# A change to a kernel

A Trainium2 kernel in Tile for eight cores. Each change is traced through the code before it is run; then its result is given, and at the end why.

## The inputs

From the reference program:

~~~python
kernel_name = 'mk_flamingo_gated_d1_seqx_r8_20ba4e'
~~~

The reference program's inputs, by name, type and shape, before any split over the cores:

~~~text
x: bfloat16 [1, 1024, 128]
ctx_768: bfloat16 [1, 6404, 96]
g_xattn: bfloat16 [1]
g_ffn: bfloat16 [1]
L0_xattn_Wq: bfloat16 [128, 128]
L0_xattn_bq: bfloat16 [128]
L0_xattn_Wk: bfloat16 [96, 128]
L0_xattn_bk: bfloat16 [128]
L0_xattn_Wv: bfloat16 [96, 128]
L0_xattn_bv: bfloat16 [128]
L0_ffn_W1: bfloat16 [8, 128, 512]
L0_ffn_b1: bfloat16 [8, 512]
L0_ffn_W2: bfloat16 [8, 512, 128]
L0_ffn_b2: bfloat16 [8, 128]
L0_ffn_Wr: bfloat16 [128, 8]
L0_ffn_br: bfloat16 [8]
~~~

## The kernel

This version passes the check below.

~~~python
from concourse import bass, mybir
from concourse.masks import make_identity
F32 = mybir.dt.float32
BF16 = mybir.dt.bfloat16
I32 = mybir.dt.int32
L_MIN, L_MAX = 1e-15, 1e15
ACT = mybir.ActivationFunctionType
ALU = mybir.AluOpType
AX = mybir.AxisListType
ET = mybir.EngineType
def input_shard_spec():
    return {"x": (None, ("core_a", "core_b", "hbm"), None)}
def kernel(tc, ins, outs):
    nc = tc.nc
    x, ctx = ins["x"], ins["ctx_768"]
    out = outs[0]
    D, T, E, H = 128, 96, 8, 512
    sizes = [4, 8, 4, 8, 8, 8, 8, 3]
    first = [sum(sizes[:g]) for g in range(len(sizes))]
    SH, SH0 = 4, 16
    shared = (3, 4, 5, 6)
    groups = [list(range(4 * g, 4 * g + 4)) for g in range(4)]
    groups += [[SH0 + 4 * r + 2 * k + c for r in range(4 * h, 4 * h + 4) for c in range(2)] for h in range(2) for k in range(2)]
    groups += [[48, 49, 50]]
    G = len(groups)
    scale = 128.0 ** -0.5
    act, dve, pe, pool, sp = nc.scalar, nc.vector, nc.tensor, nc.gpsimd, nc.sync
    with tc.sbuf_pool(name="sb", bufs=1) as sb, tc.psum_pool(name="P", bufs=1) as P:
        halves = [sb.tile([128, 4, 128], BF16, name="every%d" % h) for h in range(2)]
        ctxT_sh = [sb.tile([T, 8, 2, 128], BF16, name="ctxT_sh%d" % k) for k in range(2)]
        cc_ctx = tc.collective(replica_groups=[list(range(8))], shared_outs=[t[:] for t in ctxT_sh + halves], sems=4)
        cc = cc_ctx.__enter__()
        cnt = [0]
        def bank(b, shape, dt, n="t"):
            cnt[0] += 1
            nm = "%s_%d" % (n, cnt[0])
            return P.tile(shape, dt, offset=2048 * b, name=nm, tag=nm)
        def S(shape, dt, n):
            return sb.tile(shape, dt, name=n, tag=n)
        with tc.manual_schedule(engines={ET.PE, ET.Activation, ET.DVE, ET.Pool, ET.SP}):
            x_bf = S([128, D], BF16, "x_bf")
            wq = S([128, 128], BF16, "wq")
            wk = S([96, 128], BF16, "wk")
            bq = S([128, 1], BF16, "bq")
            wv = S([98, 129], BF16, "wv")
            gg = S([128, 2], BF16, "gg")
            w1 = S([128, E, H], BF16, "w1")
            w2 = S([128, E, 4 * 128], BF16, "w2")
            warm = S([128, 512], BF16, "warm")
            dve.memset(warm[:], 0.0)
            dve.memset(wv[:, 128:129], 0.0)
            dve.memset(wv[96:98, 0:128], 0.0)
            dve.memset(wv[96:98, 128:129], 1.0)
            dve.memset(wv[96:97, 128:129], 0.0)
            c_view = ctx[0, 0:6400, :].rearrange("(p n) d -> p (n d)", p=128)
            c_nat = {}
            def c_nat_tile(g):
                n = min(50, first[g] + sizes[g]) - first[g]
                if g not in c_nat:
                    c_nat[g] = S([128, n * T], BF16, "c_nat%d" % g)
                return c_nat[g]
            def load_ctx(g):
                t = c_nat_tile(g)
                sp.dma_start(out=t[:], in_=c_view[:, first[g] * T:first[g] * T + t.shape[1]])
            act.preload_act_table_set("natural_log_exp_and_others")
            pid = act.partition_id()
            own = S([128, 2, 2 * T], BF16, "own")
            act.dma_start(out=own[:].rearrange("p k f -> p (k f)"), in_=c_view[:, bass.ds(pid * (SH * T) + SH0 * T, SH * T)])
            sp.dma_start(out=x_bf[:], in_=x[0])
            sp.dma_start(out=wq[:], in_=ins["L0_xattn_Wq"][:, :])
            sp.dma_start(out=wk[:], in_=ins["L0_xattn_Wk"][:, :])
            for g in (0, 1, 2, 7, 3):
                load_ctx(g)
            made = {}
            ones_b = S([128, 128], BF16, "ones_b")
            pool.memset(ones_b[:], 1.0)
            rtp = S([128, 128], BF16, "rtp")
            pool.memset(rtp[:], 0.0)
            b1T = S([128, 4, 2], F32, "b1T")
            yo = S([128, D], BF16, "yo")
            def S2(shape, dt, n):
                if n not in made:
                    made[n] = S(shape, dt, n)
                return made[n]
            pool.dma_start(out=bq[:], in_=ins["L0_xattn_bq"].rearrange("(p o) -> p o", o=1))
            id_b = S([128, 128], BF16, "id_b")
            make_identity(nc, id_b[:])
            c_aug = [S([128, n, T + 2], BF16, "c_aug%d" % g) for g, n in enumerate(sizes)]
            pool.memset(c_aug[7][:, 2, :], 0.0)
            pool.memset(c_aug[7][0:4, 2, T:T + 2], 1.0)
            pool.dma_start(out=c_aug[7][0:4, 2, 0:T], in_=ctx[0, 6400:6404, :])
            wr = S([128, 8], BF16, "wr")
            br = S([128, 8], BF16, "br")
            b1 = S([128, H], BF16, "b1")
            dve.memset(b1[:], 0.0)
            b2 = S([128, 128], BF16, "b2")
            dve.memset(b2[:], 0.0)
            pool.dma_start(out=wr[:], in_=ins["L0_ffn_Wr"][:, :])
            pool.dma_start(out=b1[0:8, :], in_=ins["L0_ffn_b1"][:, :])
            eps = S([128, 1], F32, "eps")
            dve.memset(eps[:], 1e-5)
            thv = S([98, 1], F32, "thv")
            dve.memset(thv[:], 1.0)
            for g in range(8):
                n = min(sizes[g], 50 - first[g])
                dve.memset(c_aug[g][:, 0:n, T:T + 2], 1.0)
            def warmup(b, k, n=512):
                t = bank(b, [128, 512], F32, "warm")
                for _ in range(k):
                    pe.matmul(t[:, 0:n], warm[:, 0:128], warm[:, 0:n], start=True, stop=True)
            def mean_of(src, tag, p):
                st = S([p, 6], F32, "st" + tag)
                dve.bn_stats(st[:], src)
                mv = S([p, 2], F32, "mv" + tag)
                dve.bn_aggr(mv[:], st[:])
                return mv
            flat = [t[:].rearrange("p r c k -> p (r c k)") for t in ctxT_sh]
            ctxT = [flat[g % 2][:, (g - 4) // 2 * 1024:(g - 4) // 2 * 1024 + 1024] if 4 <= g < 8 else S([96, len(groups[g]) * 128], BF16, "ctxT%d" % g)[:] for g in range(G)]
            send = [S([T, 2, 128], BF16, "send%d" % k) for k in range(2)]
            def home(n):
                k = max(k for k in range(8) if first[k] <= n)
                return k, n - first[k]
            def transp(g, b, copy, part=slice(0, 4)):
                p = bank(b, [96, 4, 128], BF16, "pt")
                ns = groups[g][part]
                for i, n in enumerate(ns):
                    k, j = home(n)
                    src = c_aug[7][:, 2, 0:T] if n == 50 else c_nat[k][:, j * T:(j + 1) * T]
                    pe.transpose(p[:, i, :], src, id_b[:])
                i = 128 * (part.start or 0)
                copy(ctxT[g][:, i:i + 128 * len(ns)], p[:, 0:len(ns), :].rearrange("p n k -> p (n k)"))
            def values(g, i):
                k, j = home(groups[g][i])
                return c_aug[k][:, j, :]
            mv1 = mean_of(x_bf[:], "1", 128)
            rs1 = S([128, 1], F32, "rs1")
            act.activation(rs1[:], mv1[:, 1:2], ACT.Ln, bias=eps[:])
            act.activation(rs1[:], rs1[:], ACT.Exp, scale=-0.5)
            warmup(2, 5)
            pw = bank(4, [128, 128], BF16)
            pe.transpose(pw[:], wq[:], id_b[:])
            wqT = S([128, 128], BF16, "wqT")
            dve.tensor_copy(wqT[:], pw[:])
            pw2 = bank(5, [128, 96], BF16)
            pe.transpose(pw2[:], wk[:], id_b[0:96, 0:96])
            wkT = S([128, 96], BF16, "wkT")
            dve.tensor_copy(wkT[:], pw2[:])
            warmup(7, 3, 128)
            xn = S([128, D], BF16, "xn")
            dve.tensor_scalar(xn[:], x_bf[:], mv1[:, 0:1], rs1[:], op0=ALU.subtract, op1=ALU.mult)
            pa = bank(4, [128, 96], F32)
            pe.matmul(pa[:], wqT[:], wkT[:], start=True, stop=True)
            am = S([128, 96], BF16, "am")
            act.activation(am[:], pa[:], ACT.Copy, scale=scale)
            def send_own(k):
                p = bank(3 - k, [T, 2, 128], BF16, "psend")
                for n in range(2):
                    pe.transpose(p[:, n, :], own[:, k, n * T:(n + 1) * T], id_b[:])
                dve.tensor_copy(send[k][:], p[:])
                inc = cc.remote_dma_broadcast_einops(ctxT_sh[k][:], send[k][:], remote_sem=cc.sems[2 + k], repeat="R p c f -> S p R c f")
                cc.wait_inc(cc.sems[2 + k], inc, acquire=[ctxT_sh[k][:]])
            def aug(g, eng=dve):
                n = min(sizes[g], 50 - first[g])
                eng.tensor_copy(c_aug[g][:, 0:n, 0:T], c_nat[g][:].rearrange("p (n d) -> p n d", d=T))
            send_own(0)
            px = bank(6, [128, 128], BF16)
            pe.transpose(px[:], xn[:], id_b[:])
            xnT = S([128, 128], BF16, "xnT")
            act.copy(xnT[:].rearrange("d (b a) -> d b a", b=8), px[:].rearrange("d (a b) -> d b a", b=8))
            send_own(1)
            pc = bank(5, [96, 1], F32)
            pe.matmul(pc[:], wkT[:], bq[:], start=True, stop=True)
            cb = S([96, 1], F32, "cb")
            act.activation(cb[:], pc[:], ACT.Copy, scale=scale)
            transp(0, 0, act.copy, slice(0, 2))
            pq = bank(6, [96, 128], F32)
            pe.matmul(pq[:], am[:], xnT[:], start=True, stop=True)
            qp = S([96, 128], BF16, "qp")
            dve.tensor_scalar(qp[:], pq[:], cb[:], None, op0=ALU.add)
            for g in shared[1:]:
                pool.memset(c_nat_tile(g)[0:1, 0:1], 0.0)
                load_ctx(g)
            sp.dma_start(out=wv[0:96, 0:128], in_=ins["L0_xattn_Wv"][:, :])
            sp.dma_start(out=wv[96:97, 0:128], in_=ins["L0_xattn_bv"].rearrange("(o d) -> o d", o=1))
            x_p = S([128, D], BF16, "x_p")
            sp.dma_start(out=x_p[:], in_=x[0].rearrange("(a b) d -> b a d", b=8))
            for h in range(2):
                e = slice(4 * h, 4 * h + 4)
                sp.dma_start(out=w1[:, e, :], in_=ins["L0_ffn_W1"][e].rearrange("e d h -> d e h"))
            for h in range(2):
                e = slice(4 * h, 4 * h + 4)
                sp.dma_start(out=w2[:, e, :], in_=ins["L0_ffn_W2"][e].rearrange("e (p c) d -> p e (c d)", c=4))
            aug(0, pool)
            aug(1, pool)
            pool.dma_start(out=gg[:, 0:1], in_=ins["g_xattn"].rearrange("(o d) -> o d", o=1).to_broadcast((128, 1)))
            pool.dma_start(out=gg[:, 1:2], in_=ins["g_ffn"].rearrange("(o d) -> o d", o=1).to_broadcast((128, 1)))
            pool.dma_start(out=br[:], in_=ins["L0_ffn_br"].rearrange("(o d) -> o d", o=1).to_broadcast((128, 8)))
            pool.dma_start(out=b2[0:8, :], in_=ins["L0_ffn_b2"][:, :])
            aug(3, pool)
            aug(7, pool)
            transp(0, 1, act.copy, slice(2, 4))
            transp(1, 7, dve.tensor_copy)
            o = bank(6, [98, 128], F32, "o")
            pts = [S([128, len(c), 128], BF16, "pts%d" % g) for g, c in enumerate(groups)]
            def pv(g):
                for n in range(len(groups[g])):
                    pe.matmul(o[:], values(g, n), pts[g][:, n, :], start=(g == 0 and n == 0), stop=(g == G - 1 and n == len(groups[g]) - 1))
            th = S([128, 2], F32, "th")
            sbank = [2, 3, 4, 5, 2, 4, 0, 2, 4]
            def scores(g):
                m = len(groups[g])
                ps = bank(sbank[g], [128, 8 if m > 4 else 4, 128], F32, "ps")
                for n in range(m):
                    pe.matmul(ps[:, n, :], ctxT[g][:, n * 128:(n + 1) * 128], qp[:], start=True, stop=True)
                act.activation(pts[g][:], ps[:, 0:m, :], ACT.Exp)
            for g in range(G - 1):
                scores(g)
                if g < 3:
                    transp((2, 3, 8)[g], (0, 1, 7)[g], dve.tensor_copy)
                if 3 <= g < 7:
                    aug((2, 4, 5, 6)[g - 3])
                if g == G - 2:
                    scores(G - 1)
                if g > 1:
                    pv(g - 2)
                if g == 6:
                    wv_c = S([98, 130], BF16, "wv_c")
                    mv_w = mean_of(wv[:, 0:128], "w", 98)
                    dve.tensor_scalar(wv_c[:, 0:128], wv[:, 0:128], mv_w[:, 0:1], None, op0=ALU.subtract)
                    dve.tensor_copy(wv_c[:, 128:129], wv[:, 128:129])
                    dve.tensor_copy(wv_c[:, 129:130], mv_w[:, 0:1])
                    mv_x = mean_of(x_p[:], "x", 128)
                    x_c = S([128, D], F32, "x_c")
                    dve.tensor_scalar(x_c[:], x_p[:], mv_x[:, 0:1], None, op0=ALU.subtract)
                    act.activation(th[:], gg[:], ACT.Exp, scale=2.0)
                    dve.tensor_scalar(th[:], th[:], 1.0, None, op0=ALU.add)
                    dve.reciprocal(th[:], th[:])
                    dve.tensor_scalar(th[:], th[:], -2.0, 1.0, op0=ALU.mult, op1=ALU.add)
                    dve.tensor_copy(thv[0:97], th[0:97, 0:1])
                    wr_f = S([128, 8], F32, "wr_f")
                    dve.tensor_copy(wr_f[:], wr[:])
                    br_f = S([128, 8], F32, "br_f")
                    dve.tensor_copy(br_f[:], br[:])
                    id_f = S([128, 128], F32, "id_f")
                    dve.tensor_copy(id_f[:], id_b[:])
            pv(G - 3)
            pv(G - 2)
            pv(G - 1)
            def finish(o, check):
                yb = [None] * 8
                hb = [None] * 8
                hbank = [2, 3, 4, 5, 0, 1, 2, 4]
                ybank = [6, 7]
                order = [0, 1, 2, 3, 6, 7, 4, 5]
                def prefill_h(e):
                    hb[e] = bank(hbank[e], [128, 4, 128], F32, "h")
                    for c in range(4):
                        pe.matmul(hb[e][:, c, :], b1[:, c::4], id_b[:, e:e + 1].to_broadcast((128, 128)), start=(c == 0), stop=False)
                def prefill_h5(k, b):
                    h5[k] = bank(b, [128, 2, 128], F32, "h")
                    for c in range(2):
                        pe.matmul(h5[k][:, c, :], b1[:, 2 * k + c::4], id_b[:, 5:6].to_broadcast((128, 128)), start=(c == 0), stop=False)
                oT = S2([98, 128], BF16, "oT")
                dve.tensor_scalar(oT[:], o[:], thv[:], None, op0=ALU.mult)
                flag = None
                if check:
                    lc = S([98, 128], F32, "lc")
                    nbad = S([98, 1], F32, "nbad")
                    dve.tensor_scalar(lc[96:98, :], o[96:98, :], L_MIN, L_MAX, op0=ALU.max, op1=ALU.min)
                prefill_h(4)
                h5 = [None, None]
                prefill_h5(0, 1)
                pat = bank(7, [128, 130], F32)
                pe.matmul(pat[:], oT[:], wv_c[:], start=True, stop=True)
                x2c = S2([128, D], F32, "x2c")
                dve.scalar_tensor_tensor(x2c[:], x_c[:], pat[:, 128:129], pat[:, 0:128], op0=ALU.mult, op1=ALU.add)
                eps_l = S2([128, 1], F32, "eps_l")
                dve.tensor_scalar(eps_l[:], pat[:, 128:129], pat[:, 128:129], 1e-5, op0=ALU.mult, op1=ALU.mult)
                rc = S2([128, 1], F32, "rc")
                dve.reciprocal(rc[:], pat[:, 128:129])
                m2 = S2([128, 1], F32, "m2")
                dve.scalar_tensor_tensor(m2[:], pat[:, 129:130], rc[:], mv_x[:, 0:1], op0=ALU.mult, op1=ALU.add)
                sq = S2([128, D], F32, "sq")
                ss = S2([128, 1], F32, "ss")
                act.activation(sq[:], x2c[:], ACT.Square, accum_out=ss[:])
                rs2 = S2([128, 1], F32, "rs2")
                act.activation(rs2[:], ss[:], ACT.Ln, scale=1.0 / 128, bias=eps_l[:])
                prefill_h(0)
                prefill_h(1)
                if check:
                    pb = bank(4, [128, 4, 128], BF16)
                    for c in range(4):
                        pe.transpose(pb[:, c, :], b1[:, c::4], id_b[:])
                px2 = bank(5, [128, 128], F32)
                pe.transpose(px2[:], x2c[:], id_f[:])
                x2T = S2([128, 128], F32, "x2T")
                act.activation(rs2[:], rs2[:], ACT.Exp, scale=-0.5)
                act.copy(x2T[:], px2[:])
                if check:
                    dve.scalar_tensor_tensor(lc[96:98, :], lc[96:98, :], 1.0, o[96:98, :], op0=ALU.mult, op1=ALU.not_equal, accum_out=nbad[96:98, :])
                    dve.tensor_copy(b1T[:], pb[:, :, 6:8])
                xn2 = S2([128, D], BF16, "xn2")
                dve.tensor_scalar(xn2[:], x2c[:], rs2[:], None, op0=ALU.mult)
                x2 = S2([128, D], F32, "x2")
                dve.tensor_scalar(x2[:], x2c[:], rc[:], m2[:], op0=ALU.mult, op1=ALU.add)
                prefill_h(2)
                px3 = bank(6, [128, 128], BF16)
                pe.transpose(px3[:], xn2[:], id_b[:])
                plg = bank(7, [128, 8], F32)
                pe.matmul(plg[:], x2T[:], wr_f[:], start=True, stop=True)
                prefill_h(3)
                if check:
                    _, flag = nc.values_load_multi_w_load_instructions(nbad[96:97, 0:1].bitcast(I32), engines=(ET.PE, ET.Activation, ET.DVE), skip_runtime_bounds_check_because="any nonzero bit pattern takes the branch")
                    flag = flag[0]
                xT = S2([128, 128], BF16, "xT")
                dve.tensor_copy(xT[:], px3[:])
                lgs = S2([128, 8], F32, "lgs")
                dve.scalar_tensor_tensor(lgs[:], plg[:], rs2[:], br_f[:], op0=ALU.mult, op1=ALU.add)
                top = S2([128, 8], F32, "top")
                dve.max(top[:], lgs[:])
                lgm = S2([128, 8], F32, "lgm")
                dve.tensor_scalar(lgm[:], lgs[:], top[:, 0:1], None, op0=ALU.subtract)
                hs = [S2([128, 4, 128], BF16, "hs%d" % e) for e in range(E)]
                def l1(e):
                    if e == 7:
                        prefill_h(e)
                    if e == 6:
                        hb[e] = bank(hbank[e], [128, 4, 128], F32, "h")
                    for c in range(4):
                        pe.matmul(hb[e][:, c, :], w1[:, e, c::4], xT[:], start=(e == 6), stop=(c == 3 or e == 6))
                def relu(e, eng, c=slice(0, 4)):
                    if eng is act:
                        act.activation(hs[e][:, c, :], hb[e][:, c, :], ACT.Relu)
                    else:
                        dve.tensor_scalar(hs[e][:, c, :], hb[e][:, c, :], 0.0, None, op0=ALU.max)
                def relu_b(e, eng, cs):
                    for c in cs:
                        b = b1T[:, c, e - 6:e - 5]
                        if eng is act:
                            act.activation(hs[e][:, c, :], hb[e][:, c, :], ACT.Relu, bias=b)
                        else:
                            dve.tensor_scalar(hs[e][:, c, :], hb[e][:, c, :], b, 0.0, op0=ALU.add, op1=ALU.max)
                rt = S2([128, 8], F32, "rt")
                sm = S2([128, 1], F32, "sm")
                ya = S2([128, D], F32, "ya")
                def l2(e):
                    yb[e] = bank({5: 3, 4: 2}.get(e, ybank[order.index(e) % 2]), [128, 128], F32, "y")
                    for c in range(4):
                        pe.matmul(yb[e][:], hs[e][:, c, :], w2[:, e, c * 128:(c + 1) * 128], start=(c == 0), stop=(c == 3))
                def comb(e, dst, add):
                    dve.scalar_tensor_tensor(dst[:], yb[e][:], rt[:, e:e + 1], add[:], op0=ALU.mult, op1=ALU.add)
                l1(0)
                relu(0, act)
                act.activation(lgm[:], lgm[:], ACT.Exp)
                l1(1)
                relu(1, act)
                l1(2)
                relu(2, dve)
                dve.scalar_tensor_tensor(rt[:], lgs[:], top[:, 1:2], lgm[:], op0=ALU.is_ge, op1=ALU.mult, accum_out=sm[:])
                dve.reciprocal(sm[:], sm[:])
                dve.tensor_scalar(rt[:], rt[:], sm[:], th[:, 1:2], op0=ALU.mult, op1=ALU.mult)
                (pool if check else dve).tensor_copy(rtp[:, 0:8], rt[:])
                l1(3)
                relu(3, act)
                l2(0)
                comb(0, ya, x2)
                l1(6)
                relu_b(6, act, range(4))
                l2(1)
                comb(1, ya, ya)
                l1(7)
                relu(7, act)
                prt = bank(3, [128, 128], BF16)
                pe.transpose(prt[:], rtp[:], id_b[:])
                rtT = S2([128, 128], BF16, "rtT")
                dve.tensor_copy(rtT[:], prt[:])
                l2(2)
                comb(2, ya, ya)
                l1(4)
                relu(4, act)
                pb2 = bank(3, [128, 128], F32)
                pe.matmul(pb2[:], rtT[:], b2[:], start=True, stop=True)
                dve.tensor_add(ya[:], ya[:], pb2[:])
                l2(3)
                comb(3, ya, ya)
                prefill_h5(1, 5)
                for k in range(2):
                    for c in range(2):
                        pe.matmul(h5[k][:, c, :], w1[:, 5, 2 * k + c::4], xT[:], start=False, stop=(c == 1))
                act.activation(hs[5][:, 0:2, :], h5[0][:], ACT.Relu)
                act.activation(hs[5][:, 2:4, :], h5[1][:], ACT.Relu)
                l2(6)
                comb(6, ya, ya)
                l2(7)
                comb(7, ya, ya)
                l2(4)
                comb(4, ya, ya)
                l2(5)
                comb(5, yo, ya)
                return flag
            flag = finish(o, True)
            with tc.If(flag != 0):
                mx = S([128, G], F32, "mx")
                for g in range(G):
                    nk = len(groups[g]) * 128 if g < G - 1 else 260
                    p = bank(2 * (g % 2), [128, 1024], F32, "S")
                    for c in range(0, nk, 512):
                        d = min(c + 512, nk)
                        pe.matmul(p[:, c:d], qp[:], ctxT[g][:, c:d], start=True, stop=True)
                    dve.reduce_max(mx[:, g:g + 1], p[:, 0:nk], axis=AX.X)
                negm = S([128, 1], F32, "negm")
                dve.tensor_reduce(negm[:], mx[:], axis=AX.X, op=ALU.max, negate=True)
                dm = S([128, 128], BF16, "dm")
                dve.tensor_scalar(dm[:], id_b[:], negm[:], None, op0=ALU.mult)
                o2 = bank(6, [98, 128], F32, "o")
                for g in range(G):
                    p = bank(2 * (g % 2), [128, 8, 128], F32, "ps")
                    for n in range(len(groups[g])):
                        pe.matmul(p[:, n, :], ones_b[:], dm[:], start=True, stop=False)
                        pe.matmul(p[:, n, :], ctxT[g][:, n * 128:(n + 1) * 128], qp[:], start=False, stop=True)
                    act.activation(pts[g][:], p[:, 0:len(groups[g]), :], ACT.Exp)
                    for n in range(len(groups[g])):
                        pe.matmul(o2[:], values(g, n), pts[g][:, n, :], start=(g == 0 and n == 0), stop=(g == G - 1 and n == len(groups[g]) - 1))
                finish(o2, False)
        incs = [
            cc.remote_dma_broadcast_einops(halves[h][:], yo[64 * h:64 * h + 64, :], remote_sem=cc.sems[h], repeat="R (b a) f -> S (R a) b f", sizes={"a": 16})
            for h in range(2)
        ]
        for h in range(2):
            cc.wait_inc(cc.sems[h], incs[h], acquire=[halves[h][:]])
        cc_ctx.__exit__(None, None, None)
        rows = out[0].rearrange("(p b) d -> p b d", b=8)
        for h in range(2):
            sp.dma_start(out=rows[:, 4 * h:4 * h + 4, :], in_=halves[h][:])
~~~

## The check

Each version is built for the chip and then run in the instruction-level simulator with its race detector on. The run must end, and the outputs must be finite and agree with the reference within bounds. A version can fail by a data race, a semaphore race, a deadlock, NaN or inf, wrong values, a read of memory that it has not written, or a refusal by the build. The simulator fills memory that was never written with NaN and refuses most reads of bytes that still belong to an earlier tile. Tile gives a tile its slot at its first write; tiles of one tag take their slots in the order in which the code first writes them, while other ready work may be reordered; a deadlock over slots is found when the kernel is built.

## Change 1, to the kernel above

~~~diff
--- before.py
+++ after.py
@@ -295,31 +295,28 @@
                 pe.transpose(px2[:], x2c[:], id_f[:])
                 x2T = S2([128, 128], F32, "x2T")
                 act.activation(rs2[:], rs2[:], ACT.Exp, scale=-0.5)
-                act.copy(x2T[:], px2[:])
-                if check:
-                    dve.scalar_tensor_tensor(lc[96:98, :], lc[96:98, :], 1.0, o[96:98, :], op0=ALU.mult, op1=ALU.not_equal, accum_out=nbad[96:98, :])
-                    dve.tensor_copy(b1T[:], pb[:, :, 6:8])
+                dve.tensor_copy(x2T[:], px2[:])
                 xn2 = S2([128, D], BF16, "xn2")
                 dve.tensor_scalar(xn2[:], x2c[:], rs2[:], None, op0=ALU.mult)
-                x2 = S2([128, D], F32, "x2")
-                dve.tensor_scalar(x2[:], x2c[:], rc[:], m2[:], op0=ALU.mult, op1=ALU.add)
                 prefill_h(2)
+                plg = bank(7, [128, 8], F32)
+                pe.matmul(plg[:], x2T[:], wr_f[:], start=True, stop=True)
                 px3 = bank(6, [128, 128], BF16)
                 pe.transpose(px3[:], xn2[:], id_b[:])
-                plg = bank(7, [128, 8], F32)
-                pe.matmul(plg[:], x2T[:], wr_f[:], start=True, stop=True)
                 prefill_h(3)
-                if check:
-                    _, flag = nc.values_load_multi_w_load_instructions(nbad[96:97, 0:1].bitcast(I32), engines=(ET.PE, ET.Activation, ET.DVE), skip_runtime_bounds_check_because="any nonzero bit pattern takes the branch")
-                    flag = flag[0]
+                lgs = S2([128, 8], F32, "lgs")
+                dve.scalar_tensor_tensor(lgs[:], plg[:], rs2[:], br_f[:], op0=ALU.mult, op1=ALU.add)
                 xT = S2([128, 128], BF16, "xT")
                 dve.tensor_copy(xT[:], px3[:])
-                lgs = S2([128, 8], F32, "lgs")
-                dve.scalar_tensor_tensor(lgs[:], plg[:], rs2[:], br_f[:], op0=ALU.mult, op1=ALU.add)
                 top = S2([128, 8], F32, "top")
                 dve.max(top[:], lgs[:])
                 lgm = S2([128, 8], F32, "lgm")
                 dve.tensor_scalar(lgm[:], lgs[:], top[:, 0:1], None, op0=ALU.subtract)
+                x2 = S2([128, D], F32, "x2")
+                dve.tensor_scalar(x2[:], x2c[:], rc[:], m2[:], op0=ALU.mult, op1=ALU.add)
+                if check:
+                    dve.scalar_tensor_tensor(lc[96:98, :], lc[96:98, :], 1.0, o[96:98, :], op0=ALU.mult, op1=ALU.not_equal, accum_out=nbad[96:98, :])
+                    dve.tensor_copy(b1T[:], pb[:, :, 6:8])
                 hs = [S2([128, 4, 128], BF16, "hs%d" % e) for e in range(E)]
                 def l1(e):
                     if e == 7:
@@ -343,44 +340,45 @@
                 rt = S2([128, 8], F32, "rt")
                 sm = S2([128, 1], F32, "sm")
                 ya = S2([128, D], F32, "ya")
+                yb_acc = S2([128, D], F32, "yb")
                 def l2(e):
                     yb[e] = bank({5: 3, 4: 2}.get(e, ybank[order.index(e) % 2]), [128, 128], F32, "y")
                     for c in range(4):
                         pe.matmul(yb[e][:], hs[e][:, c, :], w2[:, e, c * 128:(c + 1) * 128], start=(c == 0), stop=(c == 3))
                 def comb(e, dst, add):
                     dve.scalar_tensor_tensor(dst[:], yb[e][:], rt[:, e:e + 1], add[:], op0=ALU.mult, op1=ALU.add)
+                act.activation(lgm[:], lgm[:], ACT.Exp)
                 l1(0)
                 relu(0, act)
-                act.activation(lgm[:], lgm[:], ACT.Exp)
-                l1(1)
-                relu(1, act)
-                l1(2)
-                relu(2, dve)
                 dve.scalar_tensor_tensor(rt[:], lgs[:], top[:, 1:2], lgm[:], op0=ALU.is_ge, op1=ALU.mult, accum_out=sm[:])
                 dve.reciprocal(sm[:], sm[:])
                 dve.tensor_scalar(rt[:], rt[:], sm[:], th[:, 1:2], op0=ALU.mult, op1=ALU.mult)
                 (pool if check else dve).tensor_copy(rtp[:, 0:8], rt[:])
+                l1(1)
+                relu(1, act)
+                l1(2)
+                relu(2, act)
                 l1(3)
-                relu(3, act)
                 l2(0)
                 comb(0, ya, x2)
+                relu(3, dve)
                 l1(6)
                 relu_b(6, act, range(4))
                 l2(1)
-                comb(1, ya, ya)
-                l1(7)
-                relu(7, act)
+                dve.tensor_scalar(yb_acc[:], yb[1][:], rt[:, 1:2], None, op0=ALU.mult)
                 prt = bank(3, [128, 128], BF16)
                 pe.transpose(prt[:], rtp[:], id_b[:])
                 rtT = S2([128, 128], BF16, "rtT")
                 dve.tensor_copy(rtT[:], prt[:])
+                l1(7)
+                relu(7, act)
                 l2(2)
                 comb(2, ya, ya)
+                pb2 = bank(3, [128, 128], F32)
+                pe.matmul(pb2[:], rtT[:], b2[:], start=True, stop=True)
+                dve.tensor_add(yb_acc[:], yb_acc[:], pb2[:])
                 l1(4)
                 relu(4, act)
-                pb2 = bank(3, [128, 128], F32)
-                pe.matmul(pb2[:], rtT[:], b2[:], start=True, stop=True)
-                dve.tensor_add(ya[:], ya[:], pb2[:])
                 l2(3)
                 comb(3, ya, ya)
                 prefill_h5(1, 5)
@@ -390,13 +388,17 @@
                 act.activation(hs[5][:, 0:2, :], h5[0][:], ACT.Relu)
                 act.activation(hs[5][:, 2:4, :], h5[1][:], ACT.Relu)
                 l2(6)
-                comb(6, ya, ya)
+                comb(6, yb_acc, yb_acc)
                 l2(7)
                 comb(7, ya, ya)
                 l2(4)
-                comb(4, ya, ya)
+                comb(4, yb_acc, yb_acc)
                 l2(5)
-                comb(5, yo, ya)
+                comb(5, ya, ya)
+                dve.tensor_add(yo[:], ya[:], yb_acc[:])
+                if check:
+                    _, flag = nc.values_load_multi_w_load_instructions(nbad[96:97, 0:1].bitcast(I32), engines=(ET.PE, ET.Activation, ET.DVE), skip_runtime_bounds_check_because="any nonzero bit pattern takes the branch")
+                    flag = flag[0]
                 return flag
             flag = finish(o, True)
             with tc.If(flag != 0):
~~~

### Trace

1. The hunks, in the diff's order.
   - Hunk 1a: the `x2T` copy moves from `act` to `dve`.
   - Hunk 1b: the check block (the final `lc`/`nbad` operation that reads `o[96:98, :]` in bank 6, and the `b1T` copy that reads `pb` in bank 4) moves from before `xn2` to after `lgm`.
   - Hunk 1c: `x2` moves after `lgm`. `plg` (bank 7) now precedes `px3` (bank 6) on PE, and `lgs` precedes `xT` on DVE.
   - Hunk 1d: the flag load leaves this place and reappears at the end of `finish`.
   - Hunk 2a: a new SBUF tile `yb_acc` appears, `[128, 128]` F32 with tag "yb". The `lgm` Exp and the `rt` chain move earlier. `relu(2)` goes to ACT and `relu(3)` to DVE.
   - Hunk 2b: expert 1 and the bias `pb2` now accumulate in `yb_acc`. `prt` (bank 3) moves before `l1(7)`, and `pb2` moves before `l1(4)`.
   - Hunk 3: the last combinations are split, `yo` comes from a `tensor_add`, and the flag load follows it.

2. The `x2T` copy. `dve.tensor_copy(x2T[:], px2[:])` has one PSUM input and an F32 SBUF output, which VectorE may do. `px2` in bank 5 is read before `prefill_h(3)` writes bank 5. This place closes on that order.

3. The two accumulators. `yb_acc` is first written by `dve.tensor_scalar(yb_acc[:], yb[1][:], rt[:, 1:2], None, op0=ALU.mult)`, after `l2(1)`. `pb2` is then added, followed by experts 6 and 4. `ya` starts as expert 0 plus `x2`, then takes 2, 3, 7 and 5. All eight experts and the bias are each counted once in `tensor_add(yo, ya, yb_acc)`. `yo` is BF16 in both versions. `S2` returns the same tile on the second call of `finish`. The name "yb" collides with no other SBUF tag, since "y_N" names are PSUM tiles. The arithmetic holds, and growth is 512 bytes per partition.

4. The router chain. `rt` reads `lgm` after its Exp and `top` after `dve.max`, and `lgs` is complete. `rtp[:, 0:8]` is written by Pool from `rt` in SBUF, then transposed into `prt`. No operand sits in PSUM for Pool. Nothing breaks here.

5. Banks in the expert phase.
   - Bank 2: `hb[0]`, read by `relu(0)`, then `hb[6]`, read by `relu_b(6)`, then `yb[4]`.
   - Bank 3: `hb[1]`, read by `relu(1)`, then `prt`, read by the `rtT` copy, then `pb2`, read by the add, then `yb[5]`.
   - Bank 4: `hb[2]`, read by `relu(2, act)`, then `hb[7]`.
   - Bank 5: `hb[3]`, read by `relu(3, dve)`, then `h5[1]`.
   - Bank 6: `yb[0]`, `yb[2]`, `yb[6]` and `yb[4]`'s default 6 is overridden to 2. Bank 7: `plg`, `yb[1]`, `yb[3]`, `yb[7]`.

   Each tile's last reader is written before the next tile's first write, so this phase is sound.

6. The flag load at the end of `finish`. It reads `nbad[96:97, 0:1]`, whose writer is now later than before but still earlier than the load. `tc.If` comes after the return. It closes on program order.

7. Does the moved `b1T` copy still read `pb` while bank 4 is its own? `pb = bank(4, [128, 4, 128], BF16)` is written by four transposes. `hbank = [2, 3, 4, 5, 0, 1, 2, 4]` gives `prefill_h(2)` a tile at bank 4: `hb[e] = bank(hbank[e], ...)`, F32, 2048 bytes, the whole bank. Before the change the copy `dve.tensor_copy(b1T[:], pb[:, :, 6:8])` stood before `prefill_h(2)`. Now `prefill_h(2)` is written first and the copy comes after `lgm`. Two tiles over the same 2 KiB therefore have crossing lifetimes.

8. What does the first write of `hb[2]` wait for? A tile gets its place at its first write, and the release of the earlier tile depends on all of that tile's accessors, the moved `b1T` copy included. So PE's first matmul of `prefill_h(2)` waits for that DVE copy.

9. Can DVE reach the copy? The order is fixed by `tc.manual_schedule`, which names both PE and DVE. The DVE order from there is `x2T`, `xn2`, `lgs`, `xT`, `top`, `lgm`, `x2`, the `nbad` operation, the `b1T` copy. `lgs` reads `plg`, written by `pe.matmul(plg[:], x2T[:], wr_f[:], ...)`. That matmul stands on PE after `prefill_h(2)`. The Trainium skill's PSUM page says matmuls start and complete in program order, and the VectorE queue is strict FIFO by the TensorE page. The cycle is: PE `prefill_h(2)` → DVE `b1T` copy → DVE `lgs` → PE `plg` → PE `prefill_h(2)`.

10. Does bank 6 show the same shape? `o = bank(6, [98, 128], F32, "o")` is read by the moved `dve.scalar_tensor_tensor(lc[96:98, :], ..., o[96:98, :], ...)`. `px3 = bank(6, ...)` is first written before it on PE. `xT` on DVE needs `px3` and stands ahead of the read of `o`. So `px3` waits for the release of `o`, which waits for a DVE instruction behind `xT`, which waits for `px3`. This is a second, independent cycle, met after the first.

11. Could the lifetimes cross without a cycle? If the placement at a fixed `offset` did not wait for later accessors, the copy would read `hb[2]`'s bytes as `pb`, and a stale-tile read would be the failure instead. The stated release rule, which counts all accessors, points to the wait.

12. Forecast by rank. The crossing of `pb` and `hb[2]` on bank 4 is certain on the first call of `finish`, on every schedule. It should surface as a deadlock over the slot, found when the kernel is built, with `o`/`px3` on bank 6 as a second one behind it. The remaining doubt is whether it is reported as a read of another tile's data. The arithmetic changes are sound and do not matter to the outcome.

Verdict before the run: it deadlocks (chance of passing: 3 in 100).

### Result

The version deadlocked.

~~~text
concourse.bass_interp.DeadlockException: Deadlock detected!
Tile h_34_512 (needed by I-513, InstMatmult from kernel.py::258) is waiting for a slot of tag 'h_34' (without tag= or offset=, a tile's tag is its name) of pool 'P' (bufs=1); live tiles on the bytes of that tag's free slots: t_32_500.
If tiles on the same bytes must be live at the same time, give one of them other bytes, for example with offset= or a larger ring window.
Core 0, ins I-514, InstMatmult from kernel.py::258 deadlocked waiting for instruction I-513, InstMatmult from kernel.py::258 to start in instruction I-514
Core 0, ins I-515, InstMatmult from kernel.py::258 deadlocked waiting for instruction I-514, InstMatmult from kernel.py::258 to start in instruction I-515
Core 0, ins I-518, InstMatmult from kernel.py::303 deadlocked waiting for instruction I-516, InstMatmult from kernel.py::258 to start in instruction I-518
Core 0, ins I-520, InstMatmult from kernel.py::305 deadlocked waiting for instruction I-518, InstMatmult from kernel.py::303 to start in instruction I-520
Core 0, ins I-522, InstMatmult from kernel.py::258 deadlocked waiting for instruction I-520, InstMatmult from kernel.py::305 to start in instruction I-522
Core 0, ins I-523, InstMatmult from kernel.py::258 deadlocked waiting for instruction I-522, InstMatmult from kernels/tile_own_6
~~~

## Trying a fix

Step 9 found it: `h_34_512` is `hb[2]`, first written by I-513, and `t_32_500` is `pb`. I-518 at line 303 is the `plg` matmul. Both check reads must precede `lgs` on DVE, which also breaks step 10's bank 6 cycle. The message is cut.

~~~diff
--- before.py
+++ after.py
@@ -299,4 +299,7 @@
                 xn2 = S2([128, D], BF16, "xn2")
                 dve.tensor_scalar(xn2[:], x2c[:], rs2[:], None, op0=ALU.mult)
+                if check:
+                    dve.scalar_tensor_tensor(lc[96:98, :], lc[96:98, :], 1.0, o[96:98, :], op0=ALU.mult, op1=ALU.not_equal, accum_out=nbad[96:98, :])
+                    dve.tensor_copy(b1T[:], pb[:, :, 6:8])
                 prefill_h(2)
                 plg = bank(7, [128, 8], F32)
@@ -315,7 +318,4 @@
                 x2 = S2([128, D], F32, "x2")
                 dve.tensor_scalar(x2[:], x2c[:], rc[:], m2[:], op0=ALU.mult, op1=ALU.add)
-                if check:
-                    dve.scalar_tensor_tensor(lc[96:98, :], lc[96:98, :], 1.0, o[96:98, :], op0=ALU.mult, op1=ALU.not_equal, accum_out=nbad[96:98, :])
-                    dve.tensor_copy(b1T[:], pb[:, :, 6:8])
                 hs = [S2([128, 4, 128], BF16, "hs%d" % e) for e in range(E)]
                 def l1(e):
~~~

With both reads right after `xn2`, `pb` and `o` end before `prefill_h(2)` and `px3` are written, and neither read needs a later PE instruction. No tile or byte is added. The later bank reuses in step 5 follow their readers. The remaining risk is the flag load at the end of `finish`, or a fault in the reordered expert phase that the deadlock hid; both look small. Chance of passing: 88 in 100.

The patched version passed the check.

The run confirms that the repaired order builds and passes the check; it was not run on a chip. The patch cures the fault, giving up the late place of both reads. Of the try's "Both check reads must precede `lgs` on DVE", only the `b1T` half is needed in the printed order: the `nbad` operation has to precede `xT`, so between `lgs` and `xT` is another place. Neither move was tested alone.

## Why change 1 failed

The deciding rule is Tile's release rule: a tile waits while an earlier one is live on its bytes, and the release counts every accessor, those written later in the code included. The message bears out the wait. Before the change both reads stood on DVE ahead of `xn2`, so neither needed PE work queued behind the first write of the bank's next tile.

On a chip. The build stops while the instructions are being ordered, so no program exists and nothing reaches a chip.

The trace in hindsight. Steps 7 to 9 decided it. The deadlock settles the doubt of step 11 for bank 4: the fixed offset does wait for the earlier tile's accessors, so no stale read occurs. Step 10's second cycle follows from the printed order but was not run alone; the patched version does not have it, since the `nbad` operation now precedes `xT` on DVE.

To carry over. When a read of a tile is moved later under a manual schedule, find the next tile on the same bytes and check that neither the read nor any instruction now ahead of it on its engine needs that tile's first write or work queued behind that write.
